# A change to a kernel

A Trainium2 kernel in raw Bass. Each change is traced through the code before it is run; then its result is given, and at the end why.

## The inputs

The reference program's inputs, by name, type and shape:

~~~text
x: float32 [128, 64, 1024]
itok_B_0_7: int32 [128]
itok_B_2182_4065: int32 [128]
itok_B_78_3631: int32 [128]
_lenS: int32 [128]
L0_cond_W_sess: float32 [8, 64, 128]
L0_cond_b_sess: float32 [8, 128]
L0_cond_W2: float32 [128, 64]
L0_cond_b2: float32 [64]
L1_cond_log_dt: float32 [64]
L1_cond_C: float32 [64, 64, 2]
L1_cond_log_A_real: float32 [64, 64]
L1_cond_A_imag: float32 [64, 64]
L1_cond_D: float32 [64]
~~~

## The kernel

This version passes the check below. Parts that the changes do not touch are left out, as marked.

~~~python
import math
from contextlib import ExitStack
import concourse.bass as bass
from concourse import mybir
ALU = mybir.AluOpType
ACT = mybir.ActivationFunctionType
AX_X = mybir.AxisListType.X
F32 = mybir.dt.float32
F16 = mybir.dt.float16
I32 = mybir.dt.int32
P = 128
SCALE = 256.0
UNSCALE = 1.0 / (SCALE * SCALE)
MAGIC = 12582912.0
TWO_PI_PARTS = (6.28125, 0.0019353071795864769)
LN2_PARTS = (0.693359375, -2.12194440054691e-04)
PI_BELOW = 3.1415925
LOWEST = -87.0
TWICE_SIN_HALF = (1.0176144365843791e-08, -3.095157979216937e-06, 0.0005208156304236139, -0.04166664486098041,
                  0.999999995696675)
COS_HALF = (-2.543995175047166e-10, 9.671914653951473e-08, -2.1700562699592253e-05, 0.0026041647592272,
            -0.12499999838779512, 0.9999999997790227)
# ... lines 23 to 39 left out
):
    B, H, T = x.shape
    S, _, HID = W_sess.shape
    N = A_imag.shape[1]
    assert B == P and HID == P and 2 * H == P and 2 * N == P
    HALF = T // 2
    PAIRS = B // 2
    NB = T // P
    CHUNK = 256
    CHUNKS = T // CHUNK
    PER = CHUNK // P
    TA = TB = 16
    BASES = (1, 4, 16, 64, 256)
    assert TA * TB == CHUNK and HALF == 512 and CHUNKS == 4 and PER == 2
    KROW = CHUNK + P
    S_SCALE = 16.0
    C_SCALE = SCALE * SCALE / S_SCALE
    x1_dram = nc.dram_tensor("x1_scratch", (H, B, T), F32).ap()
    k_dram = nc.dram_tensor("k_bounce", (H, CHUNK), F32).ap()
    k_scratch = nc.dram_tensor("k_halves", (2, H, KROW), F16)
    halves_dram = k_scratch.ap()
    NX = 8
    NW = 12
    XS = 12
    XO = XS - NX
    NS = 4
    NT = 4
    KG = 4
    HG = H // KG
    AHEAD = 3
    with ExitStack() as ctx:
        def sb(name, shape, dt):
            return ctx.enter_context(nc.sbuf_tensor(name, shape, dt))
        def sem(name):
            return ctx.enter_context(nc.semaphore(name))
        psum = ctx.enter_context(nc.psum_tensor("psum", [P, 8, HALF], F32))
        ident = sb("ident", [P, P], F32)
# ... lines 77 to 98 left out
        zeros16 = sb("zeros16", [H, P], F16)
# ... lines 100 to 133 left out
        xt = sb("xt", [P, XS, T], F32)
# ... lines 135 to 162 left out
        s_bias = sem("s_bias")
# ... lines 164 to 173 left out
        s_parC = sem("s_parC")
# ... lines 175 to 181 left out
        s_kstored = sem("s_kstored")
        x_loaded = [sem(f"x_loaded{n}") for n in range(XS)]
        w_loaded = [sem(f"w_loaded{n}") for n in range(NW)]
        x1_stored = [sem(f"x1_stored{n}") for n in range(XS)]
        hi_by_act = sem("hi_by_act")
        hi_by_dve = sem("hi_by_dve")
# ... lines 188 to 190 left out
        o_ready = sem("o_ready")
        x1_ready = sem("x1_ready")
        t_loaded = [sem(f"t_loaded{n}") for n in range(NT)]
        c_loaded = [sem(f"c_loaded{n}") for n in range(NX)]
        out_stored = [sem(f"out_stored{n}") for n in range(NX)]
        c_last = sem("c_last")
        turned = sem("turned")
        u_hi_done = sem("u_hi_done")
# ... lines 199 to 204 left out
        gen_made = sem("gen_made")
        gen_turned = sem("gen_turned")
        in_hi_done = sem("in_hi_done")
        in_split = sem("in_split")
        out_hi_done = sem("out_hi_done")
        out_split = sem("out_split")
        turn_made = sem("turn_made")
        state_made = sem("state_made")
        state_hi_done = sem("state_hi_done")
        state_split = sem("state_split")
        act_passed = sem("act_passed")
        pool_passed = sem("pool_passed")
        dve_passed = sem("dve_passed")
        tmp_done = sem("tmp_done")
        def hid_banks(s, j):
            at = 2 * (s % 2) if j == 0 else 4
            return psum[:, at:at + 2, :]
        mlp_banks = psum[:, 6:8, :]
        def flat(banks):
            return banks.rearrange("p a n -> p (a n)")
        def turn_bank(q):
            return psum[:, q, :]
        def y_bank(h, half):
            return psum[:, 2 + 2 * (h % 2) + half, :]
        def state_bank(c):
            at = 0 if c < 2 else B
            return psum[:, 6 if c == 0 else 7, at:at + B]
        in_bank = psum[:, 6, 0:CHUNK]
        mask = iota_t[:]
        small_col = {}
        def sm(name):
            if name not in small_col:
                small_col[name] = len(small_col)
            return small[:, small_col[name], :]
        kpsum = psum[:, 6, 0:HG * TB].rearrange("p (h b) -> p h b", b=TB)
        TRIG_PAIR = 8
        K_PAIR = 49
        SPLIT_PAIR = 54
        TOEP_PAIR = 58
        SHARE_PAIR = 40
        CSTEPS = H // NX
        EARLY = 2
        def parts_of(h):
            return NX if h == 0 else NX + 1 if h < EARLY else 2 if h < PARTED else 1
        PARTED = 4
        def by_dve(p):
            return p >= SHARE_PAIR and p % 2 == 1
        def act_halves(p):
            return p + 1 if p < SHARE_PAIR else SHARE_PAIR + (p - SHARE_PAIR) // 2 + 1
        def dve_halves(p):
            return (p - SHARE_PAIR) // 2 + 1
        def stored(p):
            return x1_stored[p % XS], 32 * (p // XS + 1)
        def load_rows(queue, h, begin, end):
            queue.dma_start(xt[begin:end, XO + h, :], x1_dram[h, begin:end, :]).then_inc(c_loaded[h], 16)
        block = ctx.enter_context(nc.Block())
        @block.sync
        def _(sp):
            for n, src in enumerate((channel_counts, session_ids, seq_lens)):
                sp.dma_start(ids_i[:, n, :], src.rearrange("(a b) -> a b", a=1)).then_inc(s_ids, 16)
            def load_x(p):
                sp.dma_start(xt[:, p % XS, :], x[2 * p:2 * p + 2].rearrange("b c t -> (b c) t")).then_inc(x_loaded[p % XS], 16)
            def store_x1(p):
                for j in range(2):
                    sp.dma_start(x1_dram[:, 2 * p + j:2 * p + j + 1, :].rearrange("c b t -> (c b) t"),
                                 xt[j * H:(j + 1) * H, p % XS, :]).then_inc(x1_stored[p % XS], 16)
            w_flat = w_tab[:].rearrange("p s h d -> p (s h d)")
            def offsets(at, n):
                _, values = nc.values_load_multi_w_load_instructions(
                    w_offset[0:1, 1, at:at + n], engines=[mybir.EngineType.SP],
                    min_val=0, max_val=(S - 1) * 2 * HID,
                    skip_runtime_bounds_check_because="w_offset is clamped to the table where it is made")
                return values
            def load_w(p, at):
                sp.dma_start(w_second[H:P, p % NW, :, :].rearrange("p h d -> p (h d)"),
                             w_flat[:, bass.ds(at, 2 * HID)]).then_inc(w_loaded[p % NW], 16)
            def stage1():
                for p in range(PAIRS):
                    if p % NX == 1 and p + NW - 1 < PAIRS:
                        at = offsets(p + NW - 1, min(NX, PAIRS - (p + NW - 1)))
                    if p == TRIG_PAIR:
                        store_zeros()
                    if p == K_PAIR:
                        store_turned()
                    if p == K_PAIR + 2:
                        load_turned()
                    sp.wait_ge(x1_ready, 2 * p + 2)
                    if PAIRS - NX + 2 <= p < PAIRS - 2:
                        for h in range(EARLY):
                            copy_rows(h, p)
                    store_x1(p)
                    if p == PAIRS - NX + 1:
                        for h in range(EARLY):
                            sp.wait_ge(*stored(PAIRS - XS + h))
                            for n in (p - 1, p):
                                copy_rows(h, n)
                    q = p + XS - 2
                    if p >= 2 and q < PAIRS:
                        sp.wait_ge(*stored(q - XS))
                        load_x(q)
                    if p >= 1 and p + NW - 1 < PAIRS:
                        load_w(p + NW - 1, at[(p - 1) % NX])
                    if p == SPLIT_PAIR + 1:
                        store_kernel()
                    if TOEP_PAIR <= p < TOEP_PAIR + 2:
                        if p == TOEP_PAIR:
                            sp.wait_ge(s_kstored, 64)
                        load_toeplitz(p - TOEP_PAIR, p - TOEP_PAIR)
                    if p == PAIRS - 1:
                        for h in range(EARLY + 1, PARTED):
                            load_rows(sp, h, 0, 2 * (PAIRS - NX))
            def store_turned():
                sp.wait_ge(s_kraw, 1)
                for g in range(KG):
                    sp.dma_start(k_dram[g * HG:(g + 1) * HG].rearrange("h (a b) -> a h b", b=TB),
                                 k_raw[g * 32:g * 32 + TA]).then_inc(s_kbounce, 16)
            def load_turned():
                sp.wait_ge(s_kbounce, 16 * KG)
                sp.dma_start(k_rows[:], k_dram).then_inc(s_krow, 16)
            def store_kernel():
                sp.wait_ge(s_ksplit, 1)
                for half, src in enumerate((k_hi, k_lo)):
                    sp.dma_start(halves_dram[half, :, 0:CHUNK], src[:]).then_inc(s_kstored, 16)
            def store_zeros():
                sp.wait_ge(s_zeros, 1)
                for half in range(2):
                    sp.dma_start(halves_dram[half, :, CHUNK:KROW], zeros16[:]).then_inc(s_kstored, 16)
            def load_toeplitz(h, slot):
                row = halves_dram[:, bass.ds(h, 1), :]
                sp.dma_start(toep[:, slot % NT, :, :], bass.AP(k_scratch, row.offset, [[1, P], [H * KROW, 2], [1, CHUNK]])
                             ).then_inc(t_loaded[slot % NT], 16)
            def copy_rows(h, p):
                sp.dma_start(xt[2 * p:2 * p + 2, XO + h, :], xt[h:H + h + 1:H, p % XS, :]).then_inc(c_loaded[h], 16)
            load_x(0)
            for ap, src in ((par[:, 0:N], log_A_real), (par[:, N:2 * N], A_imag),
                            (par[:, 2 * N:4 * N], C.rearrange("h n z -> h (n z)")), (ex[:, 0, :], log_dt.partition_broadcast(P))):
                sp.dma_start(ap, src).then_inc(s_par, 16)
            load_x(1)
            sp.wait_ge(s_offset, 1)
            at = offsets(0, NX)
            load_x(2)
            sp.dma_start(w2_sb[:], W2).then_inc(s_small, 16)
            sp.wait_ge(s_wsplit, 1)
            load_w(0, at[0])
            for j in range(2):
                sp.dma_start(b2_col[j * H:(j + 1) * H, :], b2.rearrange("(s a) -> s a", a=1)).then_inc(s_small, 16)
            load_w(1, at[1])
            sp.dma_start(d_col[:], D.rearrange("(s a) -> s a", a=1)).then_inc(s_small, 16)
            load_w(2, at[2])
            for p in range(3, NX):
                load_x(p)
                load_w(p, at[p])
            sp.dma_start(len_i[:], conv_lens.rearrange("(b a) -> b a", a=1)).then_inc(s_lens, 16)
            at = offsets(NX, NW - NX)
            for p in range(NX, NW):
                load_x(p)
                load_w(p, at[p - NX])
            stage1()
            def load_channel(h, slot):
                sp.dma_start(xt[:, XO + slot, :], x1_dram[bass.ds(h, 1)].rearrange("a b t -> (a b) t")).then_inc(c_loaded[slot], 16)
            def store_out(h, slot):
                sp.dma_start(out[:, bass.ds(h, 1), :].rearrange("b a t -> (b a) t"), xt[:, XO + slot, :]).then_inc(out_stored[slot], 16)
            def stage2_step(i, first, last):
                for s in range(NX):
                    h = i * NX + s
                    if last and s == NX - 1:
                        for half in range(2):
                            sp.wait_ge(out_ready, 2 * h + 1 + half)
                            cols = slice(half * HALF, (half + 1) * HALF)
                            sp.dma_start(out[:, h, cols], xt[:, XO + s, cols]).then_inc(out_stored[s], 16)
                    else:
                        sp.wait_ge(out_ready, 2 * h + 2)
                        store_out(h, s)
                    if not (last and s > 0) and not (first and s == 0):
                        nxt = (s + NX - 1) % NX
                        sp.wait_ge(out_stored[nxt], 16 * (i + (1 if s > 0 else 0)))
                        load_channel(h + NX - 1, nxt)
                    if not (last and s + NT >= NX):
# ... lines 383 to 387 left out
            for n in range(EARLY):
                sp.wait_ge(c_loaded[n], 16 * parts_of(n))
            for h in range(PARTED, NX):
                load_channel(h, h)
# ... lines 392 to 397 left out
            for s in range(NX):
                sp.wait_ge(out_stored[s], 16 * (CSTEPS + (1 if s == NX - 1 else 0)))
        @block.gpsimd
        def _(pool):
            nc.gpsimd.iota(iota_t[:], pattern=[[1, T]], base=0, channel_multiplier=0,
                           allow_small_or_imprecise_dtypes=True).then_inc(s_iota, 1)
            for n, base in enumerate(BASES):
                nc.gpsimd.memset(times[:, n:n + 1], float(base)).then_inc(s_iota, 1)
            nc.gpsimd.iota(part_index[:], pattern=[[0, 1]], base=0, channel_multiplier=1,
                           allow_small_or_imprecise_dtypes=True).then_inc(s_iota, 1)
            nc.gpsimd.memset(ident[:], 0.0).then_inc(s_ident0, 1)
            pool.wait_ge(s_ident0, 1)
            nc.gpsimd.affine_select(out=ident[:], in_=ident[:], compare_op=ALU.not_equal, fill=1.0, base=0,
                                    pattern=[[-1, P]], channel_multiplier=1).then_inc(s_ident, 1)
            done = [0]
            def link(ins):
                done[0] += 1
                ins.then_inc(s_pool, 1)
                pool.wait_ge(s_pool, done[0])
            mul = lambda o, a, b: nc.gpsimd.tensor_tensor(o, a, b, ALU.mult)
            add = lambda o, a, b: nc.gpsimd.tensor_tensor(o, a, b, ALU.add)
# ... lines 419 to 421 left out
            scaled = lambda o, a, m: nc.gpsimd.tensor_scalar(o, a, m, 1.0, ALU.mult, ALU.mult)
            pool.wait_ge(s_parC, 1)
            pool.wait_ge(s_par, 64)
            link(scaled(ex[:, 1, :], parT[:, 0, :], 1.0))
# ... lines 426 to 448 left out
            def over_times(v):
                return (v.unsqueeze(1).to_broadcast([P, 5, H]), times[:].unsqueeze(2).to_broadcast([P, 5, H]))
# ... lines 451 to 458 left out
            def polynomial(o, a, factors):
                link(line(o, a, factors[0], factors[1]))
                for c in factors[2:]:
                    link(mul(o, o, a))
                    link(shifted(o, o, c, 1.0))
# ... lines 464 to 517 left out
            def in_quarters(op, *operands):
                for q in range(4):
                    ins = op(*(v[:, q * (H // 4):(q + 1) * (H // 4)] for v in operands))
                return ins
            def by_halves(dst, top, bottom, sign):
                link(in_quarters(lambda o, a: scaled(o, a, 1.0), dst[0:N], top[0:N]))
                link(in_quarters(lambda o, a: scaled(o, a, sign), dst[N:P], bottom[N:P]))
# ... lines 525 to 591 left out
            def make_tables(i, s, first):
# ... lines 593 to 595 left out
                def near(t):
                    row = t[:, bass.ds(h, 1), 0:TB]
                    return bass.AP(row.tensor, row.offset, [row.ap[0], [1, 2], [0, TA], [1, TB]])
# ... lines 599 to 616 left out
                pool.sem_inc(pool_passed, 1)
                mul(turn_tab[:, at].rearrange("p f (k n) -> p (f k) n", n=N),
                    turn_hl[:, bass.ds(h, 1)].rearrange("p a f k -> p (a f k)").unsqueeze(2).to_broadcast([P, 4, N]),
                    ident2[:].unsqueeze(1).to_broadcast([P, 4, N])).then_inc(turn_made, 1)
                pool.wait_ge(gen_made, h + 1)
                pool.sem_inc(pool_passed, 1)
                scaled(out_tab[:, at, 0, :], gen[:, at, 0, :], C_SCALE).then_inc(out_hi_done, 1)
            for s in range(NX):
                make_tables(0, s, True)
            with pool.Fori(1, CSTEPS) as i:
                for s in range(NX):
                    make_tables(i, s, False)
        @block.scalar
        def _(act):
            act.dma_start(ws_raw[:], W_sess.rearrange("s c d -> c s d")).then_inc(s_wraw, 16)
            act.dma_start(bs_sb[:], b_sess).then_inc(s_bs, 16)
            def split_hi(p):
                act.wait_ge(x_loaded[p % XS], 16 * (p // XS + 1))
                if p >= NS:
                    act.wait_ge(h_ready, p - NS + 1)
                act.sem_inc(act_passed, 1)
                nc.scalar.activation(xs[:, p % NS, 0, :], xt[:, p % XS, :], ACT.Copy,
                                     scale=channel_scale[:, p:p + 1]).then_inc(hi_by_act, 1)
            def evacuate_kernel():
                act.wait_ge(s_kmm, 1)
                nc.scalar.activation(k_raw[:], kpsum, ACT.Copy).then_inc(s_kraw, 1)
            def stage1(begin, end):
                for p in range(begin, end):
                    act.wait_ge(h_ready, p + 1)
                    if p >= 2:
                        act.wait_ge(o_ready, 2 * p - 2)
                    for j in (1, 0):
                        act.sem_inc(act_passed, 1)
                        nc.scalar.activation(hid[:, p % 2, j, :], flat(hid_banks(p, j)), ACT.Gelu,
                                             bias=bias_all[:, 2 * p + j:2 * p + j + 1],
                                             scale=UNSCALE).then_inc(gelu_done, 1)
                        if p == K_PAIR and j == 1:
                            evacuate_kernel()
                    if p + AHEAD < PAIRS and not by_dve(p + AHEAD):
                        split_hi(p + AHEAD)
                    if p == PAIRS - 4:
                        for n in range(PAIRS - XS, PAIRS - NX):
                            act.wait_ge(*stored(n))
                    if PAIRS - 4 <= p < PAIRS - 4 + EARLY + 1:
                        load_rows(act, p - (PAIRS - 4), 0, 2 * (PAIRS - NX))
            def copy_last_rows():
                for p in (PAIRS - 2, PAIRS - 1):
                    act.wait_ge(x1_ready, 2 * p + 2)
                    for h in range(EARLY):
                        done = c_last if h == 0 and p == PAIRS - 1 else c_loaded[h]
                        act.dma_start(xt[2 * p:2 * p + 2, XO + h, :], xt[h:H + h + 1:H, p % XS, :]).then_inc(done, 16)
            act.wait_ge(s_zeros, 1)
            nc.scalar.activation(warm[:], zeros16[:, 0:1], ACT.Gelu)
            act.wait_ge(s_wraw, 16)
            nc.scalar.activation(w_tab[:, :, 0, :], ws_raw[:], ACT.Copy, scale=SCALE).then_inc(s_whi, 1)
            act.wait_ge(s_scale, 1)
            for p in range(AHEAD):
                split_hi(p)
            act.wait_ge(s_bias, 1)
            stage1(0, TRIG_PAIR)
            act.wait_ge(s_re, 1)
            nc.scalar.activation(sm("t_step"), sm("re"), ACT.Tanh, scale=0.5).then_inc(s_trig, 1)
            stage1(TRIG_PAIR, PAIRS)
            copy_last_rows()
            def split_u(i, s, q):
                h = i * NX + s
                act.wait_ge(turned, 2 * h + q + 1)
                act.sem_inc(act_passed, 1)
                nc.scalar.activation(u_hi[:, s % 2, q * (NB // 2):(q + 1) * (NB // 2), :].rearrange("p k b -> p (k b)"),
                                     turn_bank(q), ACT.Copy, scale=SCALE).then_inc(u_hi_done, 1)
            def split_in(i, s):
                h = i * NX + s
                act.wait_ge(gen_turned, h + 1)
                nc.scalar.activation(in_tab[:, s % 2, 0].rearrange("p k m -> p (k m)"), in_bank, ACT.Copy,
                                     scale=SCALE).then_inc(in_hi_done, 1)
            def split_state(h, c):
                act.wait_ge(state_made, 3 * h + c + 1)
                nc.scalar.activation(state[:, c, 0, :], state_bank(c), ACT.Copy,
                                     scale=S_SCALE * UNSCALE).then_inc(state_hi_done, 1)
            def unscale(h, s, half):
                act.wait_ge(conv_done, 2 * h + 2 - half)
                nc.scalar.activation(y_bank(s, half), y_bank(s, half), ACT.Copy, scale=UNSCALE).then_inc(y_scaled, 1)
            def step2(i, first, last):
                for s in range(NX):
                    h = i * NX + s
                    over, slot = divmod(s + 1, NX)
                    more = not (last and over)
                    begun = not (first and s == 0)
                    split_state(h, 0)
                    if begun:
# ... lines 707 to 727 left out
        def _(dve):
            chain = [0]
            def link(ins):
                chain[0] += 1
                ins.then_inc(s_chain, 1)
                dve.wait_ge(s_chain, chain[0])
            V = nc.vector
            V.memset(zeros16[:], 0.0).then_inc(s_zeros, 1)
            V.memset(ones_row[:], 1.0).then_inc(s_ones, 1)
            dve.wait_ge(s_iota, 7)
# ... lines 738 to 759 left out
            def spread_parameters():
                dve.wait_ge(s_par, 64)
                c_parts = par[:, 2 * N:4 * N].rearrange("h (n z) -> h n z", z=2)
                for k, v in enumerate((par[:, 0:N], par[:, N:2 * N], c_parts[:, :, 0], c_parts[:, :, 1])):
                    ins = V.tensor_copy(par2[:, k], v.unsqueeze(1).to_broadcast([H, 2, N]))
                ins.then_inc(s_par2, 1)
            def take_parameters():
                dve.wait_ge(s_parT, 1)
                V.tensor_copy(parT[:], psum[:, 6, 0:4 * H].rearrange("p (k h) -> p k h", k=4)).then_inc(s_parC, 1)
            def find_shortest():
                link(V.tensor_reduce(seq_min[:, 0:1], ids_f[:, 2, :], AX_X, ALU.min))
                link(V.tensor_copy(seq_min_i[:], seq_min[:, 0:1]))
            def reciprocals():
                dve.wait_ge(s_abs2, 1)
                dve.wait_ge(s_trig, 1)
                link(V.tensor_scalar(sm("one_minus_t"), sm("t_step"), -1.0, 1.0, ALU.mult, ALU.add))
                V.reciprocal(sm("inv"), sm("abs2"))
                V.reciprocal(sm("inv_t"), sm("one_minus_t")).then_inc(s_inv, 1)
            def split_hi(p):
                dve.wait_ge(h_ready, p - NS + 1)
                dve.wait_ge(x_loaded[p % XS], 16 * (p // XS + 1))
                dve.sem_inc(dve_passed, 1)
                V.tensor_scalar(xs[:, p % NS, 0, :], xt[:, p % XS, :], channel_scale[:, p:p + 1], None,
                                ALU.mult).then_inc(hi_by_dve, 1)
            def split_lo(p):
                if by_dve(p):
                    dve.wait_ge(hi_by_dve, dve_halves(p))
                else:
                    dve.wait_ge(hi_by_act, act_halves(p))
                V.scalar_tensor_tensor(out=xs[:, p % NS, 1, :], in0=xt[:, p % XS, :],
                                       scalar=channel_scale[:, p:p + 1], in1=xs[:, p % NS, 0, :],
                                       op0=ALU.mult, op1=ALU.subtract).then_inc(x_split, 1)
            def add_mlp(p, masked):
                s = p % XS
                if not masked:
                    for half in range(2):
                        cols = slice(half * HALF, (half + 1) * HALF)
                        dve.wait_ge(o_ready, 2 * p + half + 1)
                        V.scalar_tensor_tensor(out=xt[:, s, cols], in0=mlp_banks[:, half, :], scalar=b2_col[:, 0:1],
                                               in1=xt[:, s, cols], op0=ALU.add, op1=ALU.add).then_inc(x1_ready, 1)
                    return
                dve.wait_ge(o_ready, 2 * p + 2)
                if p > 0:
                    dve.wait_ge(x1_ready, 2 * p)
                dve.sem_inc(dve_passed, 1)
                V.tensor_scalar(tmp[:], flat(mlp_banks), b2_col[:, 0:1], None, ALU.add).then_inc(tmp_done, 1)
                dve.wait_ge(tmp_done, 2 * p + 1)
                V.scalar_tensor_tensor(out=tmp[:], in0=iota_t[:], scalar=seq_pair[:, p:p + 1],
                                       in1=tmp[:], op0=ALU.is_lt, op1=ALU.mult).then_inc(tmp_done, 1)
                dve.wait_ge(tmp_done, 2 * p + 2)
                V.tensor_tensor(xt[:, s, :], xt[:, s, :], tmp[:], ALU.add).then_inc(x1_ready, 2)
            def stage1(masked):
                for p in range(PAIRS):
                    if p == TRIG_PAIR:
                        reciprocals()
                    if p + AHEAD < PAIRS:
                        if by_dve(p + AHEAD):
                            split_hi(p + AHEAD)
                        split_lo(p + AHEAD)
                    add_mlp(p, masked)
            def split_u(i, s, q):
                h = i * NX + s
                blocks = slice(q * (NB // 2), (q + 1) * (NB // 2))
                dve.wait_ge(u_hi_done, 2 * h + q + 1)
                V.scalar_tensor_tensor(out=u_lo[:, s % 2, blocks, :].rearrange("p k b -> p (k b)"),
                                       in0=turn_bank(q), scalar=SCALE,
                                       in1=u_hi[:, s % 2, blocks, :].rearrange("p k b -> p (k b)"),
                                       op0=ALU.mult, op1=ALU.subtract).then_inc(u_split, 1)
            def split_in(i, s):
                h = i * NX + s
                dve.wait_ge(in_hi_done, h + 1)
                V.scalar_tensor_tensor(out=in_tab[:, s % 2, 1].rearrange("p k m -> p (k m)"), in0=in_bank, scalar=SCALE,
                                       in1=in_tab[:, s % 2, 0].rearrange("p k m -> p (k m)"),
                                       op0=ALU.mult, op1=ALU.subtract).then_inc(in_split, 1)
            def split_out(i, s):
                h = i * NX + s
                dve.wait_ge(out_hi_done, h + 1)
                dve.sem_inc(dve_passed, 1)
                V.scalar_tensor_tensor(out=out_tab[:, s % 2, 1, :], in0=gen[:, s % 2, 0, :], scalar=C_SCALE,
                                       in1=out_tab[:, s % 2, 0, :], op0=ALU.mult, op1=ALU.subtract).then_inc(out_split, 1)
            def split_state(h, c):
                dve.wait_ge(state_hi_done, 3 * h + c + 1)
                V.scalar_tensor_tensor(out=state[:, c, 1, :], in0=state_bank(c), scalar=S_SCALE * UNSCALE,
                                       in1=state[:, c, 0, :], op0=ALU.mult, op1=ALU.subtract).then_inc(state_split, 1)
            def finish(h, s, half):
                dve.wait_ge(y_scaled, 2 * h + 2 - half)
                dve.sem_inc(dve_passed, 1)
                y = y_bank(s, half)
                backwards = bass.AP(y.tensor, y.offset + HALF - 1, [y.ap[0], [-1, HALF]])
                cols = slice((1 - half) * HALF, (2 - half) * HALF)
                V.copy_predicated(xt[:, XO + s % NX, cols], mask[:, cols].bitcast(I32), backwards).then_inc(out_ready, 1)
            def step2(i, first, last):
                for s in range(NX):
                    h = i * NX + s
                    over, slot = divmod(s + 1, NX)
                    more = not (last and over)
                    begun = not (first and s == 0)
                    split_state(h, 0)
                    if more:
                        split_u(i + over, slot, 0)
                    split_state(h, 1)
                    if more:
                        split_in(i + over, slot)
                    if first and s == 1:
                        dve.wait_ge(c_last, 16)
                    if begun:
                        finish(h - 1, s - 1, 1)
                    if more:
                        split_u(i + over, slot, 1)
                    split_state(h, 2)
                    if begun:
                        finish(h - 1, s - 1, 0)
                    if more:
                        split_out(i + over, slot)
            def stage2():
                dve.wait_ge(s_lens, 16)
                link(V.tensor_copy(len_f[:], len_i[:]))
                dve.wait_ge(x1_ready, 2 * PAIRS)
                split_u(0, 0, 0)
                split_in(0, 0)
# ... lines 880 to 882 left out
                dve.wait_ge(mask_ready, 1)
                step2(0, True, False)
                with dve.Fori(1, CSTEPS - 1) as i:
                    step2(i, False, False)
                step2(CSTEPS - 1, False, True)
                for half in (1, 0):
                    finish(H - 1, NX - 1, half)
            spread_parameters()
            split_lo(0)
            dve.wait_ge(s_biasmm, 1)
            V.tensor_copy(bias_all[:], psum[:, 7, 0:B]).then_inc(s_bias, 1)
            take_parameters()
            find_shortest()
            split_lo(1)
            V.tensor_scalar(is_bottom[:], part_index[:], float(N), None, ALU.is_ge)
            V.tensor_scalar(is_top[:], part_index[:], float(N), None, ALU.is_lt)
            split_lo(2)
            dve.wait_ge(s_small, 64)
            shortest = dve.value_load(seq_min_i[0:1, 0:1])
            before = chain[0]
            with dve.If(shortest >= T):
                stage1(False)
                stage2()
            chain[0] = before
            with dve.Else():
                stage1(True)
                stage2()
        @block.tensor
        def _(pe):
            M = nc.tensor.matmul
            def keep_busy(n):
                for _ in range(n):
                    M(psum[:, 0, 0:P], zeros16[:], zeros16[:], start=True, stop=True)
            pe.wait_ge(s_zeros, 1)
            keep_busy(8)
            pe.wait_ge(s_ones, 1)
            pe.wait_ge(s_idsf, 1)
            M(psum[:, 3, 0:3 * B], ones_row[:], ids_f[:].rearrange("a n b -> a (n b)"), start=True, stop=True).then_inc(s_idsmm, 1)
            keep_busy(16)
            pe.wait_ge(s_bs, 16)
            pe.wait_ge(s_onehot, 1)
            M(psum[:, 7, 0:B], bs_sb[:], onehot[:], start=True, stop=True).then_inc(s_biasmm, 1)
            def turn_parameters():
                pe.wait_ge(s_par2, 1)
                pe.wait_ge(s_ident, 1)
                for k in range(4):
                    ins = nc.tensor.transpose(psum[:, 6, k * H:(k + 1) * H], par2[:, k].rearrange("h a n -> h (a n)"),
                                              ident[0:H, 0:H])
                ins.then_inc(s_parT, 1)
            w_flat = w_tab[:].rearrange("p s h d -> p (s h d)")
            def offsets(i):
                _, values = nc.values_load_multi_w_load_instructions(
                    w_offset[0:1, 0, bass.ds(i * NX, NX)], engines=[mybir.EngineType.PE],
                    min_val=0, max_val=(S - 1) * 2 * HID,
                    skip_runtime_bounds_check_because="w_offset is clamped to the table where it is made")
                return values
            def hidden(p, at):
                pe.wait_ge(w_loaded[p % NW], 16 * (p // NW + 1))
                pe.wait_ge(x_split, p + 1)
                if p > 0:
                    pe.wait_ge(gelu_done, 2 * p - 1)
                for bank in range(2):
                    cols = slice(bank * HALF, (bank + 1) * HALF)
                    for n, (weight, half) in enumerate(((0, 0), (0, 1), (1, 0))):
                        M(hid_banks(p, 0)[:, bank, :], w_flat[:, bass.ds(at + weight * HID, HID)],
                          xs[0:H, p % NS, half, cols], start=n == 0, stop=n == 2)
                        ins = M(hid_banks(p, 1)[:, bank, :], w_second[H:P, p % NW, weight, :],
                                xs[H:P, p % NS, half, cols], start=n == 0, stop=n == 2)
                ins.then_inc(h_ready, 1)
            def output(p):
                pe.wait_ge(gelu_done, 2 * p + 2)
                for bank in range(2):
                    if p > 0:
                        pe.wait_ge(x1_ready, 2 * p - 1 + bank)
                    for j in range(2):
                        ins = M(mlp_banks[j * H:(j + 1) * H, bank, :], w2_sb[:],
                                hid[:, p % 2, j, bank * HALF:(bank + 1) * HALF], start=True, stop=True)
                    ins.then_inc(o_ready, 1)
            def kernel_products():
                pe.wait_ge(s_gmat, 1)
                pe.wait_ge(x1_ready, 2 * K_PAIR - 2)
                for n in range(HG):
                    for g in range(KG):
                        h = g * HG + n
                        ins = M(kpsum[g * 32:g * 32 + TA, n, :], far_u[:, h, 0, :], emat[:, h, :], start=True, stop=True)
                ins.then_inc(s_kmm, 1)
            def stage1():
                for p in range(PAIRS):
                    if p % NX == 0:
                        at = offsets(p // NX)
                    hidden(p, at[p % NX])
                    if p == 1:
                        pe.wait_ge(s_small, 64)
                        pe.wait_ge(s_parC, 1)
                    if p == K_PAIR:
                        kernel_products()
                        pe.wait_ge(s_kraw, 1)
                    if p > 0:
                        output(p - 1)
                output(PAIRS - 1)
            turn_parameters()
            keep_busy(16)
            pe.wait_ge(s_offset, 1)
            pe.wait_ge(s_wsplit, 1)
            stage1()
            def turn(i, s, q, first):
                h = i * NX + s
                if q == 0:
                    pe.wait_ge(c_loaded[s], 16 * (i + parts_of(s)))
                if not (first and s == 0):
                    pe.wait_ge(u_split, 2 * h - 1 + q)
                for b in range(NB // 2):
                    k = q * (NB // 2) + b
                    ins = nc.tensor.transpose(turn_bank(q)[:, b * P:(b + 1) * P], xt[:, XO + s, k * P:(k + 1) * P], ident[:])
                ins.then_inc(turned, 1)
            def turn_first(q):
                rows = 2 * (PAIRS - 1)
                if q == 0:
                    pe.wait_ge(c_loaded[0], 16 * parts_of(0))
                for b in range(NB // 2):
                    k = q * (NB // 2) + b
                    block = slice(k * P, (k + 1) * P)
                    nc.tensor.transpose(turn_bank(q)[:, b * P:b * P + rows], xt[0:rows, XO, block], ident[0:rows, 0:rows])
                    ins = M(turn_bank(q)[:, b * P + rows:(b + 1) * P], xt[:, (PAIRS - 1) % XS, block], ident[:, 0:H + 1:H],
                            start=True, stop=True)
                ins.then_inc(turned, 1)
            def turn_gen(i, s):
                h = i * NX + s
                pe.wait_ge(gen_made, h + 1)
                for b in range(PER):
                    ins = nc.tensor.transpose(in_bank[:, b * P:(b + 1) * P], gen[:, s % 2, 1, b * P:(b + 1) * P], ident[:])
                ins.then_inc(gen_turned, 1)
            TERMS = ((0, 0), (0, 1), (1, 0))
            u_halves = (u_hi, u_lo)
            def take_in(i, s, c):
                h = i * NX + s
                if c == 0:
                    pe.wait_ge(in_split, h + 1)
                    pe.wait_ge(u_split, 2 * h + 1)
                elif c == 1:
                    pe.wait_ge(turn_made, h + 1)
                else:
                    pe.wait_ge(u_split, 2 * h + 2)
                    pe.wait_ge(state_split, 3 * h + 2)
                for b in range(PER):
                    for n, (table, half) in enumerate(TERMS):
                        ins = M(state_bank(c), in_tab[:, s % 2, table, b, :], u_halves[half][:, s % 2, PER * c + b, :],
                                start=b == 0 and n == 0, stop=c == 0 and b == PER - 1 and n == 2)
                if c > 0:
                    pe.wait_ge(state_split, 3 * h + c)
# ... lines 1033 to 1036 left out
            def chunk_of_y(s, c):
                at = CHUNK * (1 - c % 2)
                return y_bank(s, 1 - c // 2)[:, at:at + CHUNK]
            def own(i, s, c, first):
                h = i * NX + s
                if c == 0:
                    pe.wait_ge(t_loaded[s % NT], 16 * (i * (NX // NT) + s // NT + 1))
                    if not (first and s < 2):
                        pe.wait_ge(out_ready, 2 * h - 2)
                y = chunk_of_y(s, c)
                for b in range(PER):
                    for n, (half, u) in enumerate(TERMS):
                        M(y[:, 0:CHUNK - b * P], u_halves[u][:, s % 2, PER * c + b, :], toep[:, s % NT, half, b * P:CHUNK],
                          start=c % 2 == 0 and b == 0 and n == 0, stop=False)
            def carried(i, s, c):
                h = i * NX + s
                if c == 1:
                    pe.wait_ge(out_split, h + 1)
                pe.wait_ge(state_split, 3 * h + c)
                for n, (half, u) in enumerate(TERMS):
                    ins = M(chunk_of_y(s, c), state[:, c - 1, u, :], out_tab[:, s % 2, half, :],
                            start=False, stop=c % 2 == 1 and n == 2)
                if c % 2 == 1:
                    ins.then_inc(conv_done, 1)
            def step2(i, first, last):
                for s in range(NX):
                    over, slot = divmod(s + 1, NX)
                    more = not (last and over)
                    take_in(i, s, 0)
                    if more:
                        turn(i + over, slot, 0, False)
                    own(i, s, 0, first)
                    take_in(i, s, 1)
                    if more:
                        turn_gen(i + over, slot)
                        turn(i + over, slot, 1, False)
                    own(i, s, 1, first)
                    take_in(i, s, 2)
                    own(i, s, 2, first)
                    own(i, s, 3, first)
                    for c in range(1, CHUNKS):
                        carried(i, s, c)
            pe.wait_ge(x1_ready, 2 * PAIRS - 1)
            turn_first(0)
            turn_gen(0, 0)
            pe.wait_ge(x1_ready, 2 * PAIRS)
            turn_first(1)
            step2(0, True, False)
            with pe.Fori(1, CSTEPS - 1) as i:
                step2(i, False, False)
            step2(CSTEPS - 1, False, True)
_INS = ['x', 'itok_B_0_7', 'itok_B_2182_4065', 'itok_B_78_3631', '_lenS', 'L0_cond_W_sess', 'L0_cond_b_sess',
        'L0_cond_W2', 'L0_cond_b2', 'L1_cond_log_dt', 'L1_cond_C', 'L1_cond_log_A_real', 'L1_cond_A_imag', 'L1_cond_D']
_OUTS = [((128, 64, 1024), 'float32')]
def kernel(**inputs):
    import numpy as _np
    import concourse.bacc as _bacc
    from concourse import mybir as _mybir
# ... lines 1095 to 1097 left out
    for name in _INS:
        a = _np.ascontiguousarray(inputs[name])
        arrays[f"in_{name}_dram"] = a
        args.append(nc.dram_tensor(f"in_{name}_dram", a.shape, _mybir.dt.from_np(a.dtype), kind="ExternalInput").ap())
    for i, (shape, dtype) in enumerate(_OUTS):
        dt = _mybir.dt.from_np(_np.dtype(dtype))
        args.append(nc.dram_tensor(f"out_{i}_dram", shape, dt, kind="ExternalOutput").ap())
    build_cond_residual(nc, *args)
    r = _run(nc, [arrays], core_ids=[0])
    got = tuple(r.results[0][f"out_{i}_dram"] for i in range(len(_OUTS)))
    return got[0]
~~~

## The check

Each version is built for the chip and then run in the instruction-level simulator with its race detector on. The run must end, and the outputs must be finite and agree with the reference within bounds. A version can fail by a data race, a semaphore race, a deadlock, NaN or inf, wrong values, a read of memory that it has not written, or a refusal by the build. The simulator fills memory that was never written with NaN and refuses most reads of bytes that still belong to an earlier tile.

## Change 1, to the kernel above

~~~diff
--- before.py
+++ after.py
@@ -217,9 +217,9 @@
         dve_passed = sem("dve_passed")
         tmp_done = sem("tmp_done")
         def hid_banks(s, j):
-            at = 2 * (s % 2) if j == 0 else 4
+            at = 2 * (s % 2) if j == 0 else 4 if s == 0 else 6
             return psum[:, at:at + 2, :]
-        mlp_banks = psum[:, 6:8, :]
+        mlp_banks = psum[:, 4:6, :]
         def flat(banks):
             return banks.rearrange("p a n -> p (a n)")
         def turn_bank(q):
@@ -236,7 +236,7 @@
             if name not in small_col:
                 small_col[name] = len(small_col)
             return small[:, small_col[name], :]
-        kpsum = psum[:, 6, 0:HG * TB].rearrange("p (h b) -> p h b", b=TB)
+        kpsum = psum[:, 4, 0:HG * TB].rearrange("p (h b) -> p h b", b=TB)
         TRIG_PAIR = 8
         K_PAIR = 49
         SPLIT_PAIR = 54
@@ -245,7 +245,7 @@
         CSTEPS = H // NX
         EARLY = 2
         def parts_of(h):
-            return NX if h == 0 else NX + 1 if h < EARLY else 2 if h < PARTED else 1
+            return NX - 1 if h == 0 else NX + 1 if h < EARLY else 2 if h < PARTED else 1
         PARTED = 4
         def by_dve(p):
             return p >= SHARE_PAIR and p % 2 == 1
@@ -255,6 +255,9 @@
             return (p - SHARE_PAIR) // 2 + 1
         def stored(p):
             return x1_stored[p % XS], 32 * (p // XS + 1)
+        def copy_rows(queue, h, p):
+            done = c_last if h == 0 and p >= PAIRS - 2 else c_loaded[h]
+            queue.dma_start(xt[2 * p:2 * p + 2, XO + h, :], xt[h:H + h + 1:H, p % XS, :]).then_inc(done, 16)
         def load_rows(queue, h, begin, end):
             queue.dma_start(xt[begin:end, XO + h, :], x1_dram[h, begin:end, :]).then_inc(c_loaded[h], 16)
         block = ctx.enter_context(nc.Block())
@@ -289,15 +292,15 @@
                     if p == K_PAIR + 2:
                         load_turned()
                     sp.wait_ge(x1_ready, 2 * p + 2)
-                    if PAIRS - NX + 2 <= p < PAIRS - 2:
+                    if PAIRS - NX + 2 <= p < PAIRS - 4:
                         for h in range(EARLY):
-                            copy_rows(h, p)
+                            copy_rows(sp, h, p)
                     store_x1(p)
                     if p == PAIRS - NX + 1:
                         for h in range(EARLY):
                             sp.wait_ge(*stored(PAIRS - XS + h))
                             for n in (p - 1, p):
-                                copy_rows(h, n)
+                                copy_rows(sp, h, n)
                     q = p + XS - 2
                     if p >= 2 and q < PAIRS:
                         sp.wait_ge(*stored(q - XS))
@@ -333,8 +336,6 @@
                 row = halves_dram[:, bass.ds(h, 1), :]
                 sp.dma_start(toep[:, slot % NT, :, :], bass.AP(k_scratch, row.offset, [[1, P], [H * KROW, 2], [1, CHUNK]])
                              ).then_inc(t_loaded[slot % NT], 16)
-            def copy_rows(h, p):
-                sp.dma_start(xt[2 * p:2 * p + 2, XO + h, :], xt[h:H + h + 1:H, p % XS, :]).then_inc(c_loaded[h], 16)
             load_x(0)
             for ap, src in ((par[:, 0:N], log_A_real), (par[:, N:2 * N], A_imag),
                             (par[:, 2 * N:4 * N], C.rearrange("h n z -> h (n z)")), (ex[:, 0, :], log_dt.partition_broadcast(P))):
@@ -657,14 +658,20 @@
                     if p == PAIRS - 4:
                         for n in range(PAIRS - XS, PAIRS - NX):
                             act.wait_ge(*stored(n))
-                    if PAIRS - 4 <= p < PAIRS - 4 + EARLY + 1:
+                    if PAIRS - 4 <= p < PAIRS - 4 + EARLY:
                         load_rows(act, p - (PAIRS - 4), 0, 2 * (PAIRS - NX))
+                    if p == PAIRS - 2:
+                        for h in range(EARLY):
+                            copy_rows(act, h, PAIRS - 4)
             def copy_last_rows():
-                for p in (PAIRS - 2, PAIRS - 1):
-                    act.wait_ge(x1_ready, 2 * p + 2)
-                    for h in range(EARLY):
-                        done = c_last if h == 0 and p == PAIRS - 1 else c_loaded[h]
-                        act.dma_start(xt[2 * p:2 * p + 2, XO + h, :], xt[h:H + h + 1:H, p % XS, :]).then_inc(done, 16)
+                for h in range(EARLY):
+                    for p in (PAIRS - 3, PAIRS - 2):
+                        act.wait_ge(x1_ready, 2 * p + 2)
+                        copy_rows(act, h, p)
+                load_rows(act, EARLY, 0, 2 * (PAIRS - NX))
+                act.wait_ge(x1_ready, 2 * PAIRS)
+                for h in range(EARLY):
+                    copy_rows(act, h, PAIRS - 1)
             act.wait_ge(s_zeros, 1)
             nc.scalar.activation(warm[:], zeros16[:, 0:1], ACT.Gelu)
             act.wait_ge(s_wraw, 16)
@@ -861,7 +868,7 @@
                     if more:
                         split_in(i + over, slot)
                     if first and s == 1:
-                        dve.wait_ge(c_last, 16)
+                        dve.wait_ge(c_last, 32)
                     if begun:
                         finish(h - 1, s - 1, 1)
                     if more:
@@ -910,9 +917,9 @@
         @block.tensor
         def _(pe):
             M = nc.tensor.matmul
-            def keep_busy(n):
+            def keep_busy(n, bank=0):
                 for _ in range(n):
-                    M(psum[:, 0, 0:P], zeros16[:], zeros16[:], start=True, stop=True)
+                    M(psum[:, bank, 0:P], zeros16[:], zeros16[:], start=True, stop=True)
             pe.wait_ge(s_zeros, 1)
             keep_busy(8)
             pe.wait_ge(s_ones, 1)
@@ -939,7 +946,7 @@
             def hidden(p, at):
                 pe.wait_ge(w_loaded[p % NW], 16 * (p // NW + 1))
                 pe.wait_ge(x_split, p + 1)
-                if p > 0:
+                if p > 1:
                     pe.wait_ge(gelu_done, 2 * p - 1)
                 for bank in range(2):
                     cols = slice(bank * HALF, (bank + 1) * HALF)
@@ -970,10 +977,12 @@
                 for p in range(PAIRS):
                     if p % NX == 0:
                         at = offsets(p // NX)
+                    if p == 1:
+                        pe.wait_ge(s_parC, 1)
+                        pe.wait_ge(s_bias, 1)
                     hidden(p, at[p % NX])
                     if p == 1:
                         pe.wait_ge(s_small, 64)
-                        pe.wait_ge(s_parC, 1)
                     if p == K_PAIR:
                         kernel_products()
                         pe.wait_ge(s_kraw, 1)
@@ -996,15 +1005,16 @@
                     ins = nc.tensor.transpose(turn_bank(q)[:, b * P:(b + 1) * P], xt[:, XO + s, k * P:(k + 1) * P], ident[:])
                 ins.then_inc(turned, 1)
             def turn_first(q):
-                rows = 2 * (PAIRS - 1)
+                rows = 2 * (PAIRS - 2)
                 if q == 0:
                     pe.wait_ge(c_loaded[0], 16 * parts_of(0))
                 for b in range(NB // 2):
                     k = q * (NB // 2) + b
                     block = slice(k * P, (k + 1) * P)
                     nc.tensor.transpose(turn_bank(q)[:, b * P:b * P + rows], xt[0:rows, XO, block], ident[0:rows, 0:rows])
-                    ins = M(turn_bank(q)[:, b * P + rows:(b + 1) * P], xt[:, (PAIRS - 1) % XS, block], ident[:, 0:H + 1:H],
-                            start=True, stop=True)
+                    for p in (PAIRS - 2, PAIRS - 1):
+                        ins = M(turn_bank(q)[:, b * P + 2 * p:b * P + 2 * p + 2], xt[:, p % XS, block], ident[:, 0:H + 1:H],
+                                start=True, stop=True)
                 ins.then_inc(turned, 1)
             def turn_gen(i, s):
                 h = i * NX + s
@@ -1076,6 +1086,7 @@
                     own(i, s, 3, first)
                     for c in range(1, CHUNKS):
                         carried(i, s, c)
+            keep_busy(16, 1)
             pe.wait_ge(x1_ready, 2 * PAIRS - 1)
             turn_first(0)
             turn_gen(0, 0)
~~~

### Trace

1. Hunks in order.
- `hid_banks`: j=1 goes to banks 4-5 for pair 0 and banks 6-7 for every later pair. `mlp_banks` moves to 4-5.
- `kpsum` moves from bank 6 to bank 4.
- `parts_of(0)` goes from 8 to 7.
- `copy_rows` takes a queue. For h=0 and pairs 62 and 63 it counts on `c_last`.
- SP copies now stop before pair 60.
- SP's old `copy_rows` is removed.
- ACT: `load_rows` runs in the loop for h=0,1 only. The copy of pair 60 is issued at p=62. `copy_last_rows` handles pairs 61, 62, the h=2 load, and then pair 63.
- DVE waits `c_last` for 32.
- `keep_busy` gets a bank argument.
- `hidden(1)` loses its `gelu_done` wait. PE waits `s_parC` and `s_bias` before it instead.
- `turn_first` transposes 124 rows and takes pairs 62 and 63 by matmul.
- `keep_busy(16, 1)` is added before stage 2.

2. Early banks. `hidden(0)` writes banks 0-1 and 4-5. `hidden(1)` writes banks 2-3 and 6-7. Bank 6 held the parameter transposes, read by `take_parameters` (`s_parC`). Bank 7 held the bias product, whose reader increments `s_bias`. PE now waits for both. The bank 3 reader is in a left-out part (DVE lines 738 to 759). If it sits there, it precedes both `s_bias` and `x_split` 2 in the DVE's order. Neither new wait needs `hidden(1)`: `s_parT` comes from `turn_parameters` and `s_biasmm` comes from PE before stage 1, so no cycle forms.

3. Is dropping `gelu_done` for p=1 safe? Pair 1 writes none of pair 0's hidden banks (0-1, 4-5). At p=2 the wait is 3, and gelu(0) made counts 1 and 2 while gelu(1), j=1 made 3. That frees banks 0-1 and 6-7. At p=30 the wait is 59 = 2*29+1, the j=1 gelu of pair 29. The loop `for j in (1, 0)` fixes that order.

4. Output into banks 4-5. `output(0)` waits `gelu_done` 2, so the pair 0 read of banks 4-5 is over. `output(p)` waits `x1_ready` 2p-1+bank, which covers `add_mlp(p-1)`. The masked path raises `x1_ready` by 2 only after `tmp` has been taken from PSUM.

5. Kernel products in bank 4 at p=49. PE waits `x1_ready` 96, so pairs up to 47 are finished. `output(48)` comes after `s_kraw`. The partitions that `kpsum` reads outside the products hold earlier MLP results, so nothing unwritten is read.

6. Stage 2 banks. `output(63)` waits `gelu_done` 128, so all hidden banks are free: 1 for `keep_busy(16, 1)`, 0 for `turn_first(0)`, 6 for `turn_gen`. Banks 4-5 are first written by `own` for s=1, after `x1_ready` 128. `zeros16` as [64,128] by [64,128] is the same legal form as before. All of these writes are TensorE's and land in issue order by the Trainium skill's PSUM page.

7. Counts. For h=0, `c_loaded[0]` gets one `load_rows` plus copies of 56, 57, 58, 59 (SP) and 60, 61 (ACT): 7 parts, equal to NX-1. Pairs 62 and 63 make `c_last` 32. For h=1 there is 1 load plus 8 copies: 9, equal to NX+1. For h=2 the first part comes from ACT and the second is in left-out lines; 2 parts as before. The counts agree.

8. `turn_first`: rows = 2*62 = 124. Pairs 62 and 63 fill columns 124:126 and 126:128 of each 128 block. `ident[:, 0:H+1:H]` picks partitions 0 and 64, channel 0 of both batches. Their source slots are 62%12=2 and 63%12=3. `x1_ready` 127 covers pair 62 and the first half of pair 63, which are the columns q=0 reads; q=1 waits 128. `start=True` clears bits and not data, so the neighbouring columns survive.

9. Destination of the copies. Channels 0 and 1 use slots 4 and 5, last held by pairs 52 and 53. ACT waits `stored(52..55)` at p=60, before its loads and copies. That write-after-read is ordered. The h=2 load into slot 6 is covered by the same waits.

10. Source of the new copy of pair 60. At p=62 ACT runs `copy_rows(act, h, PAIRS - 4)`. It reads `xt[h:H+h+1:H, 0, :]`, since 60%12=0. The writer is DVE's `add_mlp(60)`, which raises `x1_ready` to 122. What has ACT waited for? In its loop at p=62: `act.wait_ge(h_ready, 63)` and `act.wait_ge(o_ready, 122)`. There is no `x1_ready` wait before `copy_last_rows`.

11. Does one of those imply `x1_ready` 122? `o_ready` 122 is the end of `output(60)`. Before its second bank PE waited `x1_ready` 2*60-1+1 = 120, which is pair 59 only. `add_mlp(60)` itself waits for `o_ready` 121 and 122, so it starts from the very signal that ACT uses. This orders PE before both and leaves DVE and ACT unordered.

12. Does `h_ready` 63 help? PE's order is `hidden(61)`, `output(60)`, `hidden(62)`, `output(61)`. `hidden(62)` waits `w_loaded[2]`, `x_split` 63 and `gelu_done` 123. `split_lo(62)` runs in DVE's iteration 59, before `add_mlp(59)`, so `x_split` 63 proves only `add_mlp(58)`. `load_w(62)` is issued in SP's iteration 51. `gelu_done` is ACT's own.

13. Other ACT waits. The `split_hi` calls reach p=63 no later than iteration 60, and 61 and 63 belong to DVE. `split_hi(62)` runs in iteration 59 and waits `x_loaded[2]` and `h_ready` 59. The `stored(52..55)` waits at p=60 prove `x1_ready` up to 112. None reaches 122.

14. Could time save it? Two gelus of 1024 columns run between the `o_ready` wait and the DMA, and the add may well have ended by then. In the masked path three full-width DVE operations follow `o_ready` 122. Either way no semaphore orders the SBUF write before the DMA read. The removed SP copy of pair 60 stood behind `sp.wait_ge(x1_ready, 2 * p + 2)`; that wait did not move with it.

15. The remaining copies. Pairs 61 and 62 wait `x1_ready` 124 and 126, and pair 63 waits 128. SP copies 56 and 57 at p=57 and 58, 59 at their own p, all behind SP's wait. `load_channel` for slots 8-11 waits `c_loaded[0]` and `c_loaded[1]` in full, so the sources 56..59 have been read. Only pair 60 is unguarded.

16. Weighing. Bank moves, counts and matmul shapes hold. The ACT DMA of pair 60 reads slot 0 while `add_mlp(60)` may still write it, for h=0 and h=1, in both branches. A detector working on ordering should report this before any value is compared. The forecast is a data race on `xt` slot 0.

Verdict before the run: it fails with a data race (chance of passing: 7 in 100).

### Result

The version failed with a data race.

~~~text
RaceCondition: Single-core race (core 0)
READ(xt) without proper synchronization with prior op WRITE(xt) which is DVE instruction #223, but this READ is only synchronized with DVE instructions through #220. The current op is SDMA packets on HWDGE queue of Activation (qActDynamicHW) engines 0,1 (#4 on engine 0).
Prior Instruction I-3641 : DVE TensorScalarPtr wait:S[o_ready]>=121 out=[dt.float32@xt_set:[[12288, 128], [1, 512]]] in=[dt.float32@psum_set+2048:[[4096, 128], [1, 512]], dt.float32@b2_col_set:[[1, 128], [1, 1]], dt.float32@xt_set:[[12288, 128], [1, 512]]] op0=AluOpType.add reverse0=False op1=AluOpType.add reverse1=False apply_transpose=False is_tensor_scalar_addr=False is_scalar_tensor_tensor=True is_tensor_tensor_scan=False negate_second_output=False  update:S[x1_ready]++1
Current Instruction I-2567 : ACT DMACopy out=[dt.float32@xt_set+1478656:[[12288, 2], [1, 1024]]] in=[dt.float32@xt_set:[[786432, 2], [1, 1024]]] queue=qActDynamicHW mode=Copy oob_is_err=True cce_op=AluOpType.bypass single_packet=False ant_dge_precooked=False  update:S[c_loaded0]+=16
~~~

## Trying a fix

Steps 10 and 11 found it. I-2567, updating `c_loaded0`, is ACT's copy of pair 60, h=0; I-3641, waiting `o_ready>=121`, is the first half of `add_mlp(60)`. ACT needs `x1_ready` 2*60+2 = 122 before both copies, inside `if p == PAIRS - 2`.

~~~diff
--- before.py
+++ after.py
@@ -662,4 +662,5 @@
                         load_rows(act, p - (PAIRS - 4), 0, 2 * (PAIRS - NX))
                     if p == PAIRS - 2:
+                        act.wait_ge(x1_ready, 2 * (PAIRS - 4) + 2)
                         for h in range(EARLY):
                             copy_rows(act, h, PAIRS - 4)
~~~

The wait for 122 covers both column halves of pair 60 and serves h=0 and h=1 in both branches. It cannot close a cycle: `add_mlp(60)` needs `output(60)` and thus `gelu_done` 122, which ACT gave two iterations earlier. Only the DVE raises `x1_ready`, in order. No count changes. The remaining risk is a second fault that the first hid, in the bank moves, `c_last` at 32 or left-out lines; the printed ones check out. Chance of passing: 91 in 100.

The patched version passed the check.

The pass confirms that the added wait orders both copies of pair 60; it was not run on a chip. The message is from the unmasked branch. For the masked branch the printed result does not say that a run took it, and the argument rests on the code: there `add_mlp` raises `x1_ready` by 2 with its write to `xt`. The patch cures the fault and keeps the whole change. Only the copies wait longer: ACT's next `o_ready` wait, for 124, already needs `x1_ready` 122 through PE's `output(61)`. No other printed copy lacks its wait. The bank moves and the counts passed together; no run tested one of them alone.

## Why change 1 failed

The deciding rule, from the Trainium skill's architecture overview: engines are ordered only by semaphores. It follows that a signal that releases both the writer and the reader orders neither against the other. Before the change SP copied pair 60 behind `sp.wait_ge(x1_ready, 2 * p + 2)`.

On a chip, unlucky timing would copy values without the MLP term; this was not run. The two Gelus before the DMA are no fence, since by the PSUM page the sequencer waits for dispatch, not completion.

The trace in hindsight. The forecast was right, and by the real cause. Steps 10 to 13 decided it and hold. One aside is false. Step 14 says "Two gelus of 1024 columns run between the `o_ready` wait and the DMA"; they are only dispatched between them, and nothing makes the DMA wait for their completion. The finding does not rest on it. Step 2's bank 3 reader and step 7's second h=2 part rest on left-out lines. The pass of the patched version, with one added wait, supports the closings on banks, counts and the 124-row turn as far as the simulator checks them.

To carry over. When a DMA moves to another engine's queue, list the waits that guarded it on the old queue and check that the new issuer waits for the writer's completion; a semaphore that merely releases the writer does not count.
